# A change to a kernel

A Trainium2 kernel in raw Bass. Each change is traced through the code before it is run; then its result is given, and at the end why.

## The inputs

From the reference program:

~~~python
kernel_name = 'mk_xattn_ffn_d1_seqx_r8_f5a9f1'
~~~

The reference program's inputs, by name, type and shape:

~~~text
x: float32 [16, 256, 128]
ctx_1024: float32 [16, 64, 128]
L0_xattn_Wk: float32 [128, 128]
L0_xattn_Wv: float32 [128, 128]
L0_xattn_bv: float32 [128]
L0_xattn_Wq: float32 [128, 128]
L0_xattn_bq: float32 [128]
L0_xattn_Wo: float32 [128, 128]
L0_xattn_bo: float32 [128]
L0_ffn_Wr: float32 [128, 8]
L0_ffn_br: float32 [8]
L0_ffn_W1: float32 [8, 128, 512]
L0_ffn_b1: float32 [8, 512]
L0_ffn_g1: float32 [8, 512]
L0_ffn_be1: float32 [8, 512]
L0_ffn_W2: float32 [8, 512, 128]
L0_ffn_b2: float32 [8, 128]
L0_ffn_g2: float32 [8, 128]
L0_ffn_be2: float32 [8, 128]
~~~

## The kernel

This version passes the check below. Parts that the changes do not touch are left out, as marked.

~~~python
import concourse.bass as bass
import numpy as np
from concourse import mybir
from contextlib import ExitStack
F32, F16, BF16, U32, I32 = (mybir.dt.float32, mybir.dt.float16, mybir.dt.bfloat16, mybir.dt.uint32,
                            mybir.dt.int32)
ALU = mybir.AluOpType
ACT = mybir.ActivationFunctionType
AX = mybir.AxisListType
class Count:
    def __init__(self, sem):
        self.sem, self.n = sem, 0
    def up(self, ins):
        ins.then_inc(self.sem, 1)
        self.n += 1
def build(nc, A, out):
    P = 128
    B, S, D = A["x"].shape
    KEYS = A["ctx_1024"].shape[1]
    TOKENS = B * S
    TILES = TOKENS // P
    E, _, F = A["L0_ffn_W1"].shape
    K = 2
    FC = F // P
    GT = 4
    GROUPS = TILES // GT
    EPS = 1e-5
    SCALE = float(D) ** -0.5
    CTX_TILES = B * KEYS // P
# ... lines 30 to 39 left out
    FIRST = 2 * GT
    assert GT * P == 2 * S and 2 * KEYS == P
    ctx = ExitStack()
    with ctx:
        def sb(name, shape, dt=F32):
            return ctx.enter_context(nc.sbuf_tensor(name, shape, dt))
        def signal(name):
# ... lines 47 to 52 stand in the diff
        ctx_in = A["ctx_1024"].rearrange("b s d -> (b s) d").rearrange("(i p) d -> p i d", p=P)
        ans_v = answers[TRASH:, :].rearrange("(k p i) d -> p k i d", k=K, p=P)
        ones = sb("ones", [P, P])
        ones16 = sb("ones16", [P, P], F16)
        twos = sb("twos", [P, P])
# ... lines 58 to 64 stand in the diff
        onesb = sb("onesb", [P, P], BF16)
        iota_e = sb("iota_e", [P, GT, E])
        zero_rows = sb("zero_rows", [P, E + SPARE, ROW], F16)
# ... lines 68 to 77 left out
        woT = sb("woT", [P, D + E])
        wkq = sb("wkq", [P, D])
        wkq_st = sb("wkq_st", [P, 6])
        wkq_mv = sb("wkq_mv", [P, 2])
        wvo = sb("wvo", [P, D + E])
        bcol = sb("bcol", [P, 3])
        kb_col = sb("kb_col", [P, TILES])
# ... lines 85 to 90 stand in the diff
        sdT = [sb(f"sdT{n}", [c, P]) for n, c in enumerate((FIRST, TILES - FIRST))]
        rl = [kq[:, n * F // 2:(n + 1) * F // 2].bitcast(F16).rearrange("p (c n) -> p c n", c=FC) for n in range(2)]
        vo = sb("vo", [P, CTX_TILES, D + E])
        wr = sb("wr", [P, E])
        brow = sb("brow", [P, E])
        w1f = sb("w1f", [P, E * F])
        w2f = sb("w2f", [P, E * FC, D])
        w1h, w1l, w2h, w2l = ([sb(f"{name}_{c}", [P, E * P], F16) for c in range(FC)]
                              for name in ("w1h", "w1l", "w2h", "w2l"))
        w1_last = [t[:, :].bitcast(F32) for t in w2h + w2l]
        w2_mean = sb("w2_mean", [P, E * D])
# ... lines 102 to 107 left out
        w2_rows = sb("w2_rows", [2, E * D])
        c2 = sb("c2", [P, E * D])
        g2 = sb("g2", [P, E * D])
# ... lines 111 to 123 stand in the diff
        apart, apart2, within = (sb(name, [P, TILES]) for name in ("apart", "apart2", "within"))
        st = sb("st", [P, GT, 6])
        mv = sb("mv", [P, GT, 2])
# ... lines 127 to 193 left out
        w2_flat = w2f[:, :, :].rearrange("p c d -> p (c d)")
        HG = GROUPS // 2
        ya = [part_c(w1f if g < HG else w2_flat, g % HG, K) for g in range(GROUPS)]
        res = [t[:, :].bitcast(F32).rearrange("p (i d) -> p i d", i=GT) for t in w1h + w1l]
        H = E // 2
# ... lines 199 to 201 left out
        def flat(name):
            return A[name].rearrange("e f -> (e f)")
# ... lines 204 to 209 left out
        def unit(t, n):
            return t[n % FC][:, n // FC * H * P:(n // FC + 1) * H * P].rearrange("p (e f) -> p e f", e=H)
        def unit_in(t, n):
            return t.rearrange("p (e c f) -> p e c f", e=E, c=FC)[:, n // FC * H:(n // FC + 1) * H, n % FC, :]
# ... lines 214 to 234 left out
        def half(t, h):
            return t[:, h * H * D:(h + 1) * H * D]
# ... lines 237 to 244 left out
        base = bank[5][:, 64:64 + GT * E]
# ... lines 246 to 249 left out
        ld_wkq, ld_wv, ld_wo, ld_bq, ld_bvo, ld_br, ld_b1, ld_gb, ld_b2, ld_g2, ld_be2 = (
# ... lines 251 to 255 left out
        ld_w2 = [signal(f"ld_w2_{h}") for h in range(2)]
        s_ones, s_ident, s_zeros, s_const = (signal(n) for n in (
# ... lines 258 to 267 left out
        def from_act(eng, step):
            eng.wait_ge(c_setup, ACT_SETUP.index(step) + 1)
# ... lines 270 to 278 left out
        s_copy = [signal(f"pay_copy{n}") for n in range(2)]
        s_sc = [signal(f"scatter{n}") for n in range(2)]
        q_stat, q_root1, q_root2, q_max, q_sum, q_top, q_pos, q_scale, q_tab, q_gate = (signal(n) for n in (
            "chain_stat", "chain_root1", "chain_root2", "chain_max", "chain_sum", "chain_top", "chain_pos",
            "chain_scale", "chain_tables", "chain_gate"))
        s_gexp = signal("gate_exp")
        s_gate = signal("gates")
        s_diag, s_share, p_share, s_shareT, p_be2, s_be2 = (signal(n) for n in (
# ... lines 287 to 294 stand in the diff
        p_xsT, s_xsT, p_h, s_rh, s_rl, p_y, s_sum, s_s2, s_vv, s_std1, s_u, s_ur, s_st2, s_ag2, s_std2, s_w, \
            s_rs, s_z = (signal(n) for n in (
                "pe_xsT", "xsT", "pe_h", "r_hi", "r_lo", "pe_y", "sum", "square_diag", "var1", "std1",
                "affine", "relu2", "stats2", "aggr2", "std2", "gained", "rstd", "z"))
        s_row = [signal(f"rows{n}") for n in range(NX)]
        s_ans = [signal(f"answer{n}") for n in range(NZ)]
        s_ya = [signal(f"back{g}") for g in range(GROUPS)]
        s_first, q_res, s_res = signal("first_scaled"), signal("chain_combine"), signal("combined")
        s_out = signal("stored")
        def scattered(n):
# ... lines 305 to 317 stand in the diff
        def column(eng, reg, j, width):
            drop = BITS * (j % PACK) + (F // width).bit_length() - 1
            return eng.snap((reg >> drop) & ((E - 1) * width), min_val=0, max_val=(E - 1) * width)
        @block.sync
        def sync(eng):
            for h in range(2):
                tiles = slice(h * CTX_TILES // 2, (h + 1) * CTX_TILES // 2)
                eng.dma_start(cx[:, tiles, :], ctx_in[:, tiles, :]).then_inc(ld_ctx[h], 16)
            eng.dma_start(bcol[:, 0:1], A["L0_xattn_bq"].rearrange("(p o) -> p o", o=1)).then_inc(ld_bq, 16)
# ... lines 327 to 331 left out
            eng.dma_start(gb[0:NB, :], flat("L0_ffn_g1").rearrange("(c p) -> c p", p=P)).then_inc(ld_gb, 16)
            eng.dma_start(gb[NB:2 * NB, :], flat("L0_ffn_be1").rearrange("(c p) -> c p", p=P)).then_inc(ld_gb, 16)
            for h in range(2):
                eng.dma_start(w1f[:, h * H * F:(h + 1) * H * F].rearrange("p (e f) -> p e f", e=H),
                              A["L0_ffn_W1"][h * H:(h + 1) * H].rearrange("e d f -> d e f")).then_inc(ld_w1[h], 16)
                for e_ in range(h * H, (h + 1) * H):
# ... lines 338 to 349 stand in the diff
            for h in range(2):
                eng.wait_ge(ld_w1[h], 16 * (1 + H))
            eng.dma_start(w1f[D - 1:D, :], flat("L0_ffn_b1").rearrange("(o n) -> o n", o=1)).then_inc(ld_b1, 16)
            eng.wait_ge(s_const, 1)
# ... lines 354 to 361 stand in the diff
                eng.dma_start(slots[bass.ds(row, P), :], zero_rows[:, e_, :]).then_inc(s_zero, 16)
            eng.wait_ge(s_tab, 1)
# ... lines 364 to 377 left out
        def gpsimd(eng):
            eng.memset(ones[:, :], 1.0).then_inc(s_ones, 1)
            eng.wait_ge(s_ones, 1)
            eng.affine_select(out=ident[:, :], in_=ones[:, :], compare_op=ALU.is_equal, fill=0.0, base=0,
                              pattern=[[-1, P]], channel_multiplier=1).then_inc(s_ident, 1)
            eng.memset(ones16[:, :], 1.0)
            eng.memset(onesb[:, :], 1.0)
# ... lines 385 to 392 stand in the diff
                eng.memset(pay[n][:, 0, :, D - 1:D], 1.0)
                eng.memset(pay[n][:, 0, :, 2 * D - 1:2 * D], 0.0)
            for n in range(4):
                eng.memset(sd[n][:, :], 1.0)
            for n in range(3):
                eng.memset(rh[n][:, 0:2], 1.0)
                eng.memset(rh[n][:, 2:].rearrange("p (c n) -> p c n", c=FC)[:, :, P:], 1.0)
            eng.iota(iota_e[:, :, :], [[0, GT], [1, E]], base=0, channel_multiplier=0,
# ... lines 401 to 409 left out
            eng.memset(twos[:, :], 2.0).then_inc(s_ones, 1)
            eng.wait_ge(s_ones, 3)
            eng.affine_select(out=ident16[:, :], in_=ones16[:, :], compare_op=ALU.is_equal, fill=0.0, base=0,
                              pattern=[[-1, P]], channel_multiplier=1)
            for n in range(2):
                eng.affine_select(out=square_mask[n][:, 0:P], in_=ones[:, :], compare_op=ALU.is_equal, fill=0.0,
                                  base=0, pattern=[[-1, P]], channel_multiplier=1)
                eng.affine_select(out=square_mask[n][:, P + 1:], in_=twos[:, :], compare_op=ALU.is_equal, fill=0.0,
                                  base=0, pattern=[[-1, P]], channel_multiplier=1)
            eng.wait_ge(s_zeros, 1)
            eng.iota(zero_rows[:, :, 2 * D:].bitcast(U32)[:, :, 0], [[P, E + SPARE]], base=0, channel_multiplier=1)
            eng.affine_select(out=below[:, :], in_=onesb[:, :], compare_op=ALU.is_gt, fill=0.0, base=0,
                              pattern=[[1, P]], channel_multiplier=-1)
            eng.affine_select(out=not_below[:, :], in_=onesb[:, :], compare_op=ALU.is_ge, fill=0.0, base=0,
                              pattern=[[-1, P]], channel_multiplier=1)
            eng.affine_select(out=tri[:, :, :], in_=ones[0:1, 0:E * E].rearrange("p (a b) -> p a b", a=E),
                              compare_op=ALU.is_ge, fill=0.0, base=0, pattern=[[1, E], [-1, E]],
                              channel_multiplier=0).then_inc(s_const, 1)
            for n in range(2):
                c, first = (FIRST, 0) if n == 0 else (TILES - FIRST, FIRST)
                from_act(eng, f"key_bias{n}")
                for b in range(c // 2):
                    of_tile = kb[0:c, first // 2 + b:first // 2 + b + 1, :].to_broadcast([c, 2, KEYS])
                    t = eng.affine_select(out=kb_tile[n][:, 2 * b:2 * b + 2, :], in_=of_tile, compare_op=ALU.is_equal,
                                          fill=0.0, base=-2 * b, pattern=[[-1, 2], [0, KEYS]], channel_multiplier=1)
# ... lines 435 to 462 left out
        def tensor(eng):
            def mm(dst, lhsT, rhs, start=True, stop=True):
                return eng.matmul(dst, lhsT, rhs, start=start, stop=stop)
# ... lines 466 to 473 left out
            def keys(h):
                from_act(eng, "vb" if h else "ctxT0")
                to = bank[7 if h else 4][:, :]
# ... lines 477 to 481 left out
            def sd_rows(n):
                eng.wait_ge(s_sd, n + 1)
                tiles = slice(0, FIRST) if n == 0 else slice(FIRST, TILES)
                if n == 0:
                    from_act(eng, "ctxT0")
                c = tiles.stop - tiles.start
                ends(p_setup, PE_SETUP, f"sdT{n}", done,
# ... lines 489 to 498 stand in the diff
                           n == tiles[-1])
                ends(p_setup, PE_SETUP, f"values{v}", done, t)
# ... lines 501 to 543 left out
            def base_start():
                eng.wait_ge(s_const, 1)
                from_act(eng, "key_bias1")
                mm_beside(base, ones[0:1, :], as_row(region0[0:1, :], GT), True)
            def ranks(g):
                m = mask[g % 2]
                eng.wait_ge(s_mask, g + 1)
                mm_beside(base, below[:, :], m[:, :])
                for d in range(1, GT):
                    t = mm_beside(base[:, d * E:], onesb[:, :], m[:, 0:(GT - d) * E])
                t.then_inc(p_rank, 1)
            def base_next(g):
                m = mask[g % 2]
                eng.wait_ge(s_pos, g + 1)
                mm_beside(base, not_below[:, :], m[:, :])
                for d in range(1, GT):
                    t = mm_beside(base[:, 0:(GT - d) * E], onesb[:, :], m[:, d * E:])
                t.then_inc(p_base, 1)
            def gains():
                eng.wait_ge(ld_gb, 32)
                from_act(eng, "values0")
                ends(p_setup, PE_SETUP, "gains", done,
                     eng.transpose(bank[6][:, 0:2 * NB], gb[:, :], ident[0:2 * NB, 0:2 * NB]))
# ... lines 567 to 573 stand in the diff
                if part == 0:
# ... lines 575 to 581 stand in the diff
                    t = mm(bank[6 + h][0:2, at_d:at_d + D], gm[:, n, :], w2f[:, n, :], False,
# ... lines 583 to 596 stand in the diff
            ends(p_setup, PE_SETUP, "wkq", done, mm(bank[0][:, 0:D], WK, WQ))
            eng.wait_ge(s_ident, 1)
            ctxT(0)
            eng.wait_ge(ld_bq, 16)
            ends(p_setup, PE_SETUP, "key_col", done,
                 mm(bank[1][:, 0:TILES], WK, bcol[:, 0:1].to_broadcast([P, TILES])))
# ... lines 603 to 631 left out
            gains()
            base_start()
# ... lines 634 to 655 stand in the diff
                if n > 2:
                    base_next(n - 2)
                    ranks(n - 1)
                if n < GROUPS - 2:
# ... lines 660 to 680 stand in the diff
                eng.wait_ge(s_row[j % NX], 16 * (j // NX + 1))
                if j >= 2:
                    eng.wait_ge(s_xsT, j - 1)
                to = psX[j % 2][:, 0:P].bitcast(F16)
                for n in range(2):
                    t = eng.transpose(to[:, n * P:(n + 1) * P], xs[j % NX][:, n * D:(n + 1) * D], ident16[:, :])
                t.then_inc(p_xsT, 1)
            def up(j):
                addresses(j)
                hi, lo = xsT[j % 2][:, 0:P], xsT[j % 2][:, P:2 * P]
                eng.wait_ge(s_xsT, j + 1)
                if j >= 3:
                    eng.wait_ge(s_rl, j - 2)
                for c in range(FC):
                    dst = psH[j % 3][:, c * P:(c + 1) * P]
                    wh, wl = (chunk(t, j, c) for t in (w1h, w1l))
                    mm(dst, wh, hi, True, False)
                    mm(dst, wh, lo, False, False)
                    t = mm(dst, wl, hi, False, True)
                t.then_inc(p_h, 1)
# ... lines 701 to 742 left out
            for g in range(GROUPS):
                to = psX[g // HG][0:GT * E, g % HG * P:(g % HG + 1) * P]
# ... lines 745 to 751 left out
            for g in range(GROUPS):
# ... lines 753 to 756 left out
                mm(bank[2 + g % 6][:, :], shareT[:, g * P:(g + 1) * P], be2_diag[:, :]).then_inc(p_be2, 1)
        @block.scalar
        def scalar(eng):
            def copy(dst, src):
                return eng.activation(dst, src, ACT.Copy)
# ... lines 762 to 773 left out
                setup(f"sdT{n}", sdT[n][:, :], bank[2][0:sdT[n].shape[0], 256:256 + P])
            def values(v):
# ... lines 776 to 782 stand in the diff
            def root1_guess(n):
                tiles = slice(0, FIRST) if n == 0 else slice(FIRST, TILES)
                eng.wait_ge(s_var1, n + 1)
                root_guess(ve1[:, tiles], y1[:, tiles], s_guess1)
# ... lines 787 to 789 left out
            def xT_copy(g):
# ... lines 791 to 793 left out
                copy(xT[g % 2][:, :], bank[0][:, :]).then_inc(s_xT, 1)
            def probs(g):
# ... lines 796 to 798 left out
                for i in range(GT):
                    n, to = g * GT + i, by_place(i)
                    t = eng.activation(ex[:, to, :], bank[1][:, i * KEYS:(i + 1) * KEYS], ACT.Exp, bias=nmax[:, i:i + 1],
                                       scale=rstd1[:, n:n + 1], accum_out=psum_[:, to:to + 1])
                t.then_inc(s_prob, 1)
            def pT_copy(g):
                eng.wait_ge(p_pT, g + 1)
                if g >= 1:
                    eng.wait_ge(p_attn, g)
                copy(pT[:, :, :], bank[2][:, 0:2 * P].rearrange("p (q k) -> p q k", q=2)).then_inc(s_pT, 1)
# ... lines 809 to 814 left out
            def xt_(g):
# ... lines 816 to 819 left out
                for i in range(GT):
                    t = eng.activation(xt[:, i, :], x2[:, g * GT + i, 0:D], ACT.Identity, bias=nmr2[:, i:i + 1],
                                       scale=rstd2[:, i:i + 1])
                t.then_inc(s_xt, 1)
            def pay_hi(g):
# ... lines 825 to 827 left out
                if g == 0:
                    eng.wait_ge(s_const, 1)
                copy(pay[g % 2][:, 0, :, 0:D - 1], xt[:, :, 0:D - 1]).then_inc(s_hi, 1)
                copy(pay[g % 2][:, :, :, 2 * D:2 * D + 2].bitcast(U32)[:, :, :, 0],
                     home_row[:, :, g * GT:(g + 1) * GT]).then_inc(s_home, 1)
            def square_sum(col, src, room, c):
                eng.activation(room[c][:, :].rearrange("p (e f) -> p e f", e=E), of_chunk(src, c), ACT.Square,
                               accum_out=ss[:, col * FC + c:col * FC + c + 1]).then_inc(s_ss, 1)
            def w_down(n):
                eng.wait_ge(s_w2c, (n // FC + 1) * H)
                eng.activation(unit(w2h, n), unit_in(w2_flat, n), ACT.Copy, scale=sc[:, 1:2]).then_inc(s_w2h, 1)
            def w_up(n):
                eng.activation(unit(w1h, n), unit_in(w1f[:, :], n), ACT.Copy, scale=sc[:, 0:1]).then_inc(s_w1h, 1)
# ... lines 841 to 852 stand in the diff
            eng.dma_start(WO, A["L0_xattn_Wo"]).then_inc(ld_wo, 16)
            eng.dma_start(WV, A["L0_xattn_Wv"]).then_inc(ld_wv, 16)
            eng.dma_start(bcol[:, 1:2], A["L0_xattn_bv"].rearrange("(p o) -> p o", o=1)).then_inc(ld_bvo, 16)
            eng.dma_start(bcol[:, 2:3], A["L0_xattn_bo"].rearrange("(p o) -> p o", o=1)).then_inc(ld_bvo, 16)
            eng.dma_start(brow[:, :], row1("L0_ffn_br").to_broadcast([P, E])).then_inc(ld_br, 16)
            eng.wait_ge(s_ones, 2)
            eng.activation(gs[0:1, 0:1], ones[0:1, 0:1], ACT.Exp).then_inc(c_exp, 1)
# ... lines 860 to 877 left out
            for n in range(1, GROUPS + 1):
# ... lines 879 to 881 left out
                    probs(n)
                if n > 2:
# ... lines 884 to 889 stand in the diff
                    xT_copy(n + 1)
# ... lines 891 to 908 stand in the diff
                    square_sum(1, w2_flat, w1h, c)
                if n == min(UP_SQUARES):
                    eng.wait_ge(ld_b1, 16)
# ... lines 912 to 925 stand in the diff
            def turn_copy(j):
                eng.wait_ge(p_xsT, j + 1)
                if j >= 2:
                    eng.wait_ge(p_h, j - 1)
                copy(xsT[j % 2][:, :], psX[j % 2][:, 0:P].bitcast(F16)).then_inc(s_xsT, 1)
# ... lines 931 to 953 left out
            def std2(j):
# ... lines 955 to 957 left out
                eng.activation(sd2(j), mv2[j % 4][:, 1:2], ACT.Sqrt, bias=epsS[:, 1:2]).then_inc(s_std2, 1)
            def scaled(j):
# ... lines 960 to 962 left out
                eng.activation(z[j % NZ], w_[j % 3], ACT.Copy, scale=rs2(j)).then_inc(s_z, 1)
# ... lines 964 to 970 left out
            for p in range(SLOT_TILES + LAG2):
# ... lines 972 to 985 left out
                if p == SLOT_TILES + 1:
                    for h in range(2):
                        eng.wait_ge(p_share, h + 1)
                        eng.wait_ge(s_zero, 16 * (E + 1))
                        copy(shareT[:, h * HG * P:(h + 1) * HG * P], psX[h][0:GT * E, :]).then_inc(s_shareT, 1)
# ... lines 991 to 1001 left out
        def vector(eng):
            stat, root1, root2, smx, sums, tops, poss, scl, tabs, gat = (Count(q) for q in (
                q_stat, q_root1, q_root2, q_max, q_sum, q_top, q_pos, q_scale, q_tab, q_gate))
            def wkq_centred():
                wkq_ = Count(q_wkq)
                from_pe(eng, "wr_mean")
                eng.scalar_tensor_tensor(out=ident_wr[:, D:], in0=bank[6][:, 256:256 + E], scalar=-1.0 / D, in1=wr[:, :],
                                         op0=ALU.mult, op1=ALU.add).then_inc(c_wrc, 1)
# ... lines 1010 to 1030 left out
            def var1_(n):
                tiles = slice(0, FIRST) if n == 0 else slice(FIRST, TILES)
# ... lines 1033 to 1040 left out
                eng.scalar_tensor_tensor(out=ve1[:, tiles], in0=within[:, tiles], scalar=1.0 / D, in1=apart2[:, tiles],
                                         op0=ALU.mult, op1=ALU.add).then_inc(s_var1, 1)
            def root1_(n):
                tiles = slice(0, FIRST) if n == 0 else slice(FIRST, TILES)
# ... lines 1045 to 1052 left out
                eng.tensor_tensor(dev1[:, tiles], v, r, ALU.mult).then_inc(s_sd, 1)
                root1.up(eng.tensor_scalar(nrstd1[:, tiles], r, -1.0, None, ALU.mult))
            def max_(g):
# ... lines 1056 to 1062 left out
                eng.tensor_tensor(nmax[:, :], smax[:, :], nrstd1[:, g * GT:(g + 1) * GT], ALU.mult).then_inc(s_smax, 1)
            def normed(g):
                eng.wait_ge(s_prob, g + 1)
                sums.up(eng.reciprocal(rsum[:, :], psum_[:, :]))
                if g >= 1:
                    eng.wait_ge(p_pT, g)
                eng.wait_ge(q_sum, sums.n)
                eng.tensor_tensor(prob[:, :, :], ex[:, :, :], per_key(rsum[:, :]), ALU.mult).then_inc(s_norm, 1)
            def stats2(g):
# ... lines 1072 to 1082 left out
                eng.tensor_scalar(ve2[:, :], mv[:, :, 1], EPS, None, ALU.add).then_inc(s_var, 1)
# ... lines 1084 to 1105 left out
            def pay_lo(g):
                p = pay[g % 2]
                if g == 0:
                    eng.wait_ge(s_const, 1)
# ... lines 1110 to 1144 left out
            def gains():
                from_pe(eng, "gains")
                scl.up(eng.tensor_copy(gbT[:, :], bank[6][:, 0:2 * NB]))
                eng.tensor_scalar(gm[:, :, 0], bank[6][:, 0:NB], 1.0 / F, None, ALU.mult)
                eng.tensor_copy(gm[:, :, 1], bank[6][:, NB:2 * NB]).then_inc(s_gm, 1)
                eng.wait_ge(q_scale, scl.n)
                scl.up(eng.tensor_reduce(gmax[:, :], g1c[:, :], AX.X, ALU.max, apply_absolute_value=True))
                eng.wait_ge(q_scale, scl.n)
# ... lines 1153 to 1179 stand in the diff
                eng.tensor_tensor(cols(w1f, e_)[0:D - 1, :], cols(w1f, e_)[0:D - 1, :], w1_last[e_][0:D - 1, :],
                                  ALU.subtract).then_inc(s_w1x, 1)
            def w_centred(e_):
# ... lines 1183 to 1189 stand in the diff
                                                 in1=w2_mean[:, e_ * D:(e_ + 1) * D], op0=ALU.mult, op1=ALU.subtract)
                t.then_inc(s_w2c, 1)
            def w_down_lo(n):
                eng.wait_ge(s_w2h, n + 1)
                eng.scalar_tensor_tensor(out=unit(w2l, n), in0=unit_in(w2_flat, n), scalar=sc[:, 1:2], in1=unit(w2h, n),
                                         op0=ALU.mult, op1=ALU.subtract).then_inc(s_w2l, 1)
            def w_up_lo(n):
                eng.wait_ge(s_w1h, n + 1)
                eng.scalar_tensor_tensor(out=unit(w1l, n), in0=unit_in(w1f[:, :], n), scalar=sc[:, 0:1], in1=unit(w1h, n),
                                         op0=ALU.mult, op1=ALU.subtract).then_inc(s_w1l, 1)
            def tables():
                end = base[0:1, 0:E]
# ... lines 1202 to 1237 stand in the diff
                tabs.up(eng.tensor_scalar(sb_[:, :], sx[:, :], float(REGION), None, ALU.mult))
                eng.wait_ge(q_tab, tabs.n)
                eng.tensor_copy(packed[:, :], packf[:, :])
                tabs.up(eng.scalar_tensor_tensor(out=sa[:, :], in0=sa[:, :], scalar=float(P), in1=sb_[:, :],
                                                 op0=ALU.mult, op1=ALU.add))
# ... lines 1243 to 1247 left out
            def gates():
# ... lines 1249 to 1253 left out
                eng.tensor_tensor(gate[:, 1, :], ge_[:, :], gate[:, 0, :], ALU.mult).then_inc(s_gate, 1)
            def shares_():
                eng.wait_ge(s_gate, 1)
                for k in range(K):
                    by_expert = gate[:, k, :].rearrange("p (g i a) -> p g i a", g=GROUPS, a=1)
                    t = eng.tensor_tensor(shares[:, k, :, :, :], oh[:, :, k, :, :],
                                          by_expert.to_broadcast([P, GROUPS, GT, E]), ALU.mult)
                gat.up(t)
                eng.wait_ge(q_gate, gat.n)
# ... lines 1263 to 1274 stand in the diff
            var1_(0)
            root1_(0)
            stats1(2)
# ... lines 1278 to 1280 left out
            normed(0)
# ... lines 1282 to 1285 left out
            eng.wait_ge(s_const, 1)
            for n in range(1, GROUPS + 1):
                if 2 < n < GROUPS:
                    max_(n)
                stats2(n - 1)
# ... lines 1291 to 1313 stand in the diff
                weights(n, 3)
                if n == 1:
# ... lines 1316 to 1321 stand in the diff
            regs = [pack_reg(eng, q) for q in range(PACKS)]
            off = {}
            def r_lo(j):
# ... lines 1325 to 1327 left out
                eng.scalar_tensor_tensor(out=rl[j % 2][:, :, :], in0=psH[j % 3][:, :].rearrange("p (c n) -> p c n", c=FC),
                                         scalar=0.0, in1=rh_all(j), op0=ALU.max, op1=ALU.subtract).then_inc(s_rl, 1)
            def square_sums(j):
# ... lines 1331 to 1333 left out
                eng.tensor_tensor_reduce(squares[:, :], psY[j % 3][:, D:D + 2 * P + 1], square_mask[j % 2][:, :], 1.0, 0.0,
                                         ALU.mult, ALU.add, s2[j % 4][:, :]).then_inc(s_s2, 1)
# ... lines 1336 to 1339 left out
            def affine(j):
# ... lines 1341 to 1343 left out
                eng.scalar_tensor_tensor(out=u[j % 3], in0=psY[j % 3][:, 0:D], scalar=rs1(j),
                                         in1=c2[:, bass.ds(off[j], D)], op0=ALU.mult, op1=ALU.add).then_inc(s_u, 1)
# ... lines 1346 to 1353 left out
            def gained(j):
# ... lines 1355 to 1357 left out
                eng.scalar_tensor_tensor(out=w_[j % 3], in0=ur[j % 3], scalar=mv2[j % 4][:, 0:1],
                                         in1=g2[:, bass.ds(off[j], D)], op0=ALU.subtract, op1=ALU.mult).then_inc(s_w, 1)
# ... lines 1360 to 1416 left out
~~~

## The check

Each version is built for the chip and then run in the instruction-level simulator with its race detector on. The run must end, and the outputs must be finite and agree with the reference within bounds. A version can fail by a data race, a semaphore race, a deadlock, NaN or inf, wrong values, a read of memory that it has not written, or a refusal by the build. The simulator fills memory that was never written with NaN and refuses most reads of bytes that still belong to an earlier tile. The race detector takes semaphore waits and drains, with what follows from them, as order. Queue order serves between TensorE's matmuls and transposes, except in the row-tile case below; on another engine it does not order a compute instruction's write after an earlier compute instruction's read, whatever the distance. It also counts as data races, when nothing orders them, two engines on one PSUM bank and 32-partition quadrant, reads included; two matmuls from different row tiles of one tiling mode into one bank and quadrant; and two Pool instructions in which different Q7 cores both read or both write the same 16 partitions, the cores being counted from each operand's start partition. A wait on an engine's compute instruction covers its earlier compute instructions. Most reads of SBUF or PSUM bytes last written under another tensor's name are refused, padding included.

## Change 1, to the kernel above

~~~diff
--- before.py
+++ after.py
@@ -47,6 +47,7 @@
             return ctx.enter_context(nc.semaphore(name))
         bank = [ctx.enter_context(nc.psum_tensor(f"bank{i}", [P, 512], F32)) for i in range(8)]
         slots = nc.dram_tensor("slot_rows", (E * REGION + SPARE * P, ROW), F16).ap()
+        w2_sums = nc.dram_tensor("w2_sums", (2, E * D), F32).ap()
         answers = nc.dram_tensor("answers", (TRASH + K * TOKENS, D), F32).ap()
         x_in = A["x"].rearrange("b (p q) d -> p b (q d)", q=2)
         out_v = out.rearrange("b (p q) d -> p b q d", q=2)
@@ -58,7 +59,6 @@
         ident_wr = sb("ident_wr", [P, D + E])
         ident = ident_wr[:, 0:P]
         ident16 = sb("ident16", [P, P], F16)
-        pick_row = sb("pick_row", [2, 2, P])
         second = sb("second", [1, 2])
         below = sb("below", [P, P], BF16)
         not_below = sb("not_below", [P, P], BF16)
@@ -85,6 +85,8 @@
         vb_row = sb("vb_row", [1, D + E])
         kq = sb("kq", [P, CTX_TILES * P])
         kb = sb("kb", [TILES, B, KEYS])
+        ident_sc = [wkq[:, :], woT[:, 0:P]]
+        minus16 = twos[:, 0:P // 2].bitcast(F16)
         kb_room = sb("kb_room", [P, (TILES - FIRST) * KEYS])
         kb_tile = [sb("kb_tile0", [FIRST, FIRST, KEYS]),
                    kb_room[0:TILES - FIRST, :].rearrange("p (i k) -> p i k", k=KEYS)]
@@ -111,13 +113,11 @@
         be2_diag = sb("be2_diag", [GT * E, GT * D])
         ss = sb("ss", [P, 2 * FC + 1])
         gmax = sb("gmax", [P, 1])
-        total = sb("total", [P, 2 * FC + 1])
         bound = sb("bound", [P, 2])
         top_exp = sb("top_exp", [P, 2])
         half_exp = sb("half_exp", [P, 2], U32)
         sc_exp = sb("sc_exp", [P, 2], U32)
         sc = sb("sc", [P, 2])
-        sc2 = sb("sc2", [P, 2])
         squared = sb("squared", [P, 2])
         epsS = sb("epsS", [P, 2])
         st1a = sb("st1a", [P, TILES, 6])
@@ -287,8 +287,9 @@
             "be2_diag", "shares", "pe_shares", "sharesT", "pe_offsets", "offsets"))
         s_gm, s_ss, s_ss3, p_tot, s_tot, s_scale, s_w1x = (signal(n) for n in (
             "gains", "square_sums", "gain_square", "pe_totals", "totals", "scale", "w1_less_last"))
-        p_rows, s_rows_, p_mean, s_mean, p_off, s_c2 = (signal(n) for n in (
-            "pe_w2_rows", "w2_rows", "pe_w2_mean", "w2_mean", "pe_offset", "c2"))
+        p_rows, s_rows_, st_sums, ld_off, s_c2, p_low, s_low = (signal(n) for n in (
+            "pe_w2_rows", "w2_rows", "w2_sums", "ld_offset", "c2", "pe_low", "low_copied"))
+        ld_mean = [signal(f"ld_mean{h}") for h in range(2)]
         s_w2c, s_w2h, s_w2l, s_w1h, s_w1l = (signal(n) for n in (
             "w2_centred", "w2_hi", "w2_lo", "w1_hi", "w1_lo"))
         s_tail, s_tab, s_zero = signal("tails"), signal("tables"), signal("zeroed")
@@ -305,13 +306,15 @@
             return 16 * K * GT * (n // 2 + 1)
         def answered(j):
             return 16 * (j // NZ + 1)
-        LESS_LAST = {2: (0, 1, 2, 3), 3: (4, 5, 6, 7)}
-        CENTRE = {4: (None, None, None, 0), 5: (1, 2, None, 3), 6: (None, None, 4, 5), 7: (6, None, 7, None)}
-        UP_LO = {6: (0, None, None, None), 7: (None, 1, None, 2), 8: (3, 4, 5, 6)}
+        NONE = ((),) * 4
+        LESS_LAST = {2: ((0,), (), (), (1, 2, 3, 4)), 3: ((), (), (), (5, 6, 7))}
+        CENTRE = {4: ((), (), (), (0,)), 5: ((), (1,), (2,), (3,)), 6: ((), (), (4,), (5,)), 7: ((6,), (), (7,), ())}
+        UP_LO = {7: ((), (3,), (), ()), 8: ((4,), (5,), (), ())}
         DOWN_SQUARES = {2: (0, 1), 3: (2, 3)}
         UP_SQUARES = {3: (0,), 4: (1, 2, 3)}
-        UP_HI = {5: (0,), 6: (1, 2, 3, 4, 5), 7: (6, 7)}
-        DOWN_HI = {7: (0, 1, 2), 8: (3, 4, 5, 6, 7)}
+        UP_HI = {5: (0, 1, 2), 6: (3, 4, 5, 6), 7: (7,)}
+        DOWN_HI = {7: (0, 1), 8: (2, 3, 4, 5, 6, 7)}
+        UP_BY_PE, DOWN_BY_PE = 3, 6
         block = ctx.enter_context(nc.Block())
         def pack_reg(eng, q):
             return eng.value_load(packed[0:1, q:q + 1], min_val=0, max_val=F * ((1 << (BITS * PACK)) - 1))
@@ -338,12 +341,6 @@
                     eng.dma_start(w1_last[e_], A["L0_ffn_W1"][e_, D - 1:D, :].to_broadcast([P, F])
                                   ).then_inc(ld_w1[h], 16)
             eng.dma_start(b2row[:, :], flat("L0_ffn_b2").rearrange("(o n) -> o n", o=1)).then_inc(ld_b2, 16)
-            for h in range(2):
-                eng.dma_start(w2f[:, h * H * FC:(h + 1) * H * FC, :],
-                              A["L0_ffn_W2"][h * H:(h + 1) * H].rearrange("e (c p) d -> p (e c) d", p=P)
-                              ).then_inc(ld_w2[h], 16)
-            eng.dma_start(g2[:, :], flat("L0_ffn_g2").rearrange("(o n) -> o n", o=1).to_broadcast([P, E * D])
-                          ).then_inc(ld_g2, 16)
             eng.wait_ge(s_diag, 1)
             for i in range(GT):
                 eng.dma_start(be2_diag[i * E:(i + 1) * E, i * D:(i + 1) * D], A["L0_ffn_be2"]).then_inc(ld_be2, 16)
@@ -354,8 +351,25 @@
             eng.dma_start(slots[E * REGION:, :].rearrange("(n p) r -> p n r", p=P), zero_rows[:, E:, :]
                           ).then_inc(s_zero, 16)
             for g in range(GROUPS):
+                if g in (3, 5):
+                    h = g // 4
+                    eng.wait_ge(s_rows_, h + 1)
+                    eng.dma_start(half(w2_sums, h), half(w2_rows, h)).then_inc(st_sums, 16)
+                    eng.wait_ge(st_sums, 16 * (h + 1))
+                    eng.dma_start(half(w2_mean, h), half(w2_sums[0:1, :], h).to_broadcast([P, H * D])
+                                  ).then_inc(ld_mean[h], 16)
                 eng.wait_ge(s_lo, g + 1)
                 eng.dma_start(pay[g % 2][:, 1, :, 0:2 * D], pay[g % 2][:, 0, :, 0:2 * D]).then_inc(s_copy[g % 2], 16)
+                if g in (3, 5):
+                    eng.dma_start(half(c2, h), half(w2_sums[1:2, :], h).to_broadcast([P, H * D])).then_inc(ld_off, 16)
+                if g > 0:
+                    continue
+                for h in range(2):
+                    eng.dma_start(w2f[:, h * H * FC:(h + 1) * H * FC, :],
+                                  A["L0_ffn_W2"][h * H:(h + 1) * H].rearrange("e (c p) d -> p (e c) d", p=P)
+                                  ).then_inc(ld_w2[h], 16)
+                eng.dma_start(g2[:, :], flat("L0_ffn_g2").rearrange("(o n) -> o n", o=1).to_broadcast([P, E * D])
+                              ).then_inc(ld_g2, 16)
             eng.wait_ge(s_tail, 1)
             for e_ in range(E):
                 row = eng.value_load(tail[0:1, e_:e_ + 1], min_val=e_ * REGION, max_val=e_ * REGION + TOKENS)
@@ -385,8 +399,6 @@
             eng.memset(guess0[:, :], 0.5 * LN2 * (BIAS - 0.043)).then_inc(s_ones, 1)
             for n in range(2):
                 eng.memset(second[:, n:n + 1], float(n))
-                eng.affine_select(out=pick_row[:, n, :], in_=ones[0:2, :], compare_op=ALU.is_equal, fill=0.0,
-                                  base=-n, pattern=[[0, P]], channel_multiplier=1)
             eng.memset(be2_diag[:, :], 0.0).then_inc(s_diag, 1)
             eng.memset(zero_rows[:, :, :], 0.0).then_inc(s_zeros, 1)
             for n in range(2):
@@ -489,10 +501,10 @@
                      eng.transpose(bank[2][0:c, 256:256 + P], dev1[:, tiles], ident[:, :]))
             def values(v):
                 tiles = range(3 * v, min(3 * v + 3, CTX_TILES))
-                from_act(eng, ("vb", "keys1", "values0")[v])
+                from_act(eng, ("vb", "keys1", "values1")[v])
                 if v == 2:
-                    eng.wait_ge(s_gm, 1)
-                to = bank[6 + v % 2][:, 0:len(tiles) * (D + E)]
+                    eng.wait_ge(s_tot, 1)
+                to = bank[7 if v == 1 else 6][:, 0:len(tiles) * (D + E)]
                 mm(to, ones[0:1, :], repeat(vb_row[:, :], len(tiles)), stop=False)
                 for c, n in enumerate(tiles):
                     t = mm(to[:, c * (D + E):(c + 1) * (D + E)], cxT[:, n * P:(n + 1) * P], wvo[:, :], False,
@@ -567,7 +579,7 @@
             def totals():
                 eng.wait_ge(s_ss, 2 * FC)
                 eng.wait_ge(s_ss3, 1)
-                eng.wait_ge(s_mean, 1)
+                eng.wait_ge(s_rows_, 1)
                 mm(bank[6][:, 0:2 * FC + 1], ones[:, :], ss[:, :]).then_inc(p_tot, 1)
             def w_rows(h, part):
                 first = h * H * FC
@@ -575,7 +587,8 @@
                     eng.wait_ge(ld_b2, 16)
                     eng.wait_ge(s_gm, 1)
                     eng.wait_ge(ld_w2[h], 16)
-                    from_act(eng, "values2")
+                    if h:
+                        from_act(eng, "values1")
                     mm(bank[6 + h][0:2, :], second[:, :], half(b2row, h), stop=False)
                 for n in range(first + part * H * FC // 2, first + (part + 1) * H * FC // 2):
                     at_d = (n // FC) % H * D
@@ -583,14 +596,24 @@
                            n % (H * FC) == H * FC - 1)
                 if part:
                     t.then_inc(p_rows, 1)
-            def w_mean(h):
-                eng.wait_ge(s_rows_, h + 1)
-                mm(bank[6 + h][:, :], pick_row[:, 0, :], half(w2_rows, h)).then_inc(p_mean, 1)
-            def w_offset(h):
-                if h == 0:
-                    eng.wait_ge(s_tot, 1)
-                eng.wait_ge(s_mean, h + 1)
-                mm(bank[6 + h][:, :], pick_row[:, 1, :], half(w2_rows, h)).then_inc(p_off, 1)
+            def low_to(k):
+                if k == 0:
+                    from_act(eng, "values2")
+                elif k == 1:
+                    eng.wait_ge(s_rows_, 2)
+                else:
+                    eng.wait_ge(s_low, k - 1)
+                return bank[6 + k % 2][:, :]
+            def up_low(n):
+                to = low_to(n)
+                eng.wait_ge(s_w1h, n + 1)
+                mm(to, ident_sc[0], unit_in(w1f[:, :], n), stop=False)
+                mm(to, minus16, unit(w1h, n), False).then_inc(p_low, 1)
+            def down_low(n):
+                to = low_to(UP_BY_PE + n)
+                eng.wait_ge(s_w2h, n + 1)
+                mm(to, ident_sc[1], unit_in(w2_flat, n), stop=False)
+                mm(to, minus16, unit(w2h, n), False).then_inc(p_low, 1)
             eng.wait_ge(s_ones, 1)
             eng.wait_ge(ld_wkq, 48)
             ends(p_setup, PE_SETUP, "wr_mean", done, mm(bank[6][:, 256:256 + E], ones[:, :], wr[:, :]))
@@ -634,22 +657,19 @@
             xT_(2)
             skip(1)
             for n in range(1, GROUPS + 1):
-                if n == 2:
-                    base_next(0)
-                if n <= 2:
-                    ranks(n - 1)
+                if n == 1:
+                    ranks(0)
                 if n < GROUPS:
                     probT(n)
-                    if n == 3:
-                        from_act(eng, "values2")
+                    if n in (3, 6):
+                        from_act(eng, f"values{n // 3}")
                     attend(n)
                 if n == 1:
                     sd_rows(1)
                     from_act(eng, "keys1")
-                if n in (4, 6):
-                    w_mean(n // 5)
-                if n == 5:
-                    totals()
+                if n == 2:
+                    base_next(0)
+                    ranks(1)
                 if n < GROUPS - 1:
                     score_bias(n + 1)
                     score_of(n + 1, range(GT))
@@ -660,21 +680,31 @@
                     xT_(n + 2)
                 if n < GROUPS - 1:
                     skip(n + 1)
-                if n == 1:
+                if n == 2:
                     values(1)
+                if n == 3:
+                    w_rows(0, 0)
+                    w_rows(0, 1)
+                if n == 4:
+                    totals()
+                    w_rows(1, 0)
+                if n == 5:
+                    w_rows(1, 1)
                     values(2)
-                if n in (2, 3):
-                    w_rows(0, n - 2)
-                if n in (4, 5):
-                    w_rows(1, n - 4)
-                if n in (6, 7):
-                    w_offset(n - 6)
+                if n == 6:
+                    up_low(0)
+                if n == 7:
+                    up_low(1)
+                    up_low(2)
             base_next(GROUPS - 1)
+            for n in range(DOWN_BY_PE):
+                down_low(n)
             eng.wait_ge(s_gate, 1)
             eng.wait_ge(s_tab, 1)
-            eng.wait_ge(s_w1l, E)
-            eng.wait_ge(s_w2l, E)
-            eng.wait_ge(s_c2, 2)
+            eng.wait_ge(s_low, UP_BY_PE + DOWN_BY_PE)
+            eng.wait_ge(s_w1l, E - UP_BY_PE)
+            eng.wait_ge(s_w2l, E - DOWN_BY_PE)
+            eng.wait_ge(s_c2, 1)
             regs = [pack_reg(eng, q) for q in range(PACKS)]
             off = {}
             def turn(j):
@@ -776,7 +806,7 @@
                 tiles = slice(3 * v, min(3 * v + 3, CTX_TILES))
                 n = tiles.stop - tiles.start
                 setup(f"values{v}", vo[:, tiles, :],
-                      bank[6 + v % 2][:, 0:n * (D + E)].rearrange("p (c d) -> p c d", c=n))
+                      bank[7 if v == 1 else 6][:, 0:n * (D + E)].rearrange("p (c d) -> p c d", c=n))
             def root_guess(v, y_, sem):
                 eng.activation(y_, v.bitcast(U32), ACT.Exp, bias=guess0[:, 0:1], scale=-0.5 * LN2 / (1 << MANTISSA)
                                ).then_inc(sem, 1)
@@ -841,12 +871,21 @@
             def w_rows_copy(h):
                 eng.wait_ge(p_rows, h + 1)
                 copy(half(w2_rows, h), bank[6 + h][0:2, :]).then_inc(s_rows_, 1)
-            def w_mean_copy(h):
-                eng.wait_ge(p_mean, h + 1)
-                copy(half(w2_mean, h), bank[6 + h][:, :]).then_inc(s_mean, 1)
-            def c2_copy(h):
-                eng.wait_ge(p_off, h + 1)
-                eng.activation(half(c2, h), bank[6 + h][:, :], ACT.Copy, scale=sc[:, 1:2]).then_inc(s_c2, 1)
+            def c2_scaled():
+                eng.wait_ge(ld_off, 32)
+                eng.activation(c2[:, :], c2[:, :], ACT.Copy, scale=sc[:, 1:2]).then_inc(s_c2, 1)
+            def scaled_ident():
+                eng.wait_ge(s_const, 1)
+                for n in range(2):
+                    eng.activation(ident_sc[n], ident[:, :], ACT.Copy, scale=sc[:, n:n + 1])
+                eng.activation(minus16, ident16[:, :], ACT.Copy, scale=-1.0)
+            def low_copy(k, dst):
+                eng.wait_ge(p_low, k + 1)
+                copy(dst, bank[6 + k % 2][:, :].rearrange("p (e f) -> p e f", e=H)).then_inc(s_low, 1)
+            def w_up_low(n):
+                low_copy(n, unit(w1l, n))
+            def w_down_low(n):
+                low_copy(UP_BY_PE + n, unit(w2l, n))
             eng.dma_start(WK, A["L0_xattn_Wk"]).then_inc(ld_wkq, 16)
             eng.dma_start(WQ, A["L0_xattn_Wq"]).then_inc(ld_wkq, 16)
             eng.dma_start(wr[:, :], A["L0_ffn_Wr"]).then_inc(ld_wkq, 16)
@@ -884,6 +923,8 @@
                     root2_guess(n - 1)
                 if n == 1:
                     keys(1)
+                if n in (3, 6):
+                    values(n // 3)
                 if n in (4, 6):
                     w_rows_copy(n // 5)
                 if n < GROUPS - 1:
@@ -891,18 +932,16 @@
                 if 2 < n < GROUPS:
                     pT_copy(n)
                 xt_(n - 1)
+                if n == 2:
+                    pT_copy(2)
                 pay_hi(n - 1)
-                if n <= 2:
-                    pT_copy(n)
-                if n in (4, 6):
-                    w_mean_copy(n // 5)
+                if n == 1:
+                    pT_copy(1)
                 if n < GROUPS:
                     x2_copy(n)
                 if n == 1:
                     sd_rows(1)
                 if n == 2:
-                    values(1)
-                    values(2)
                     eng.wait_ge(ld_w2[0], 16)
                     eng.wait_ge(ld_w2[1], 16)
                 for c in DOWN_SQUARES.get(n, ()):
@@ -912,14 +951,21 @@
                     eng.wait_ge(s_w1x, E)
                 for c in UP_SQUARES.get(n, ()):
                     square_sum(0, w1f[:, :], w1l, c)
-                if n in (7, 8):
-                    c2_copy(n - 7)
                 if n == min(UP_HI):
                     eng.wait_ge(s_scale, 1)
+                    scaled_ident()
+                if n == 7:
+                    w_up_low(0)
+                    c2_scaled()
+                if n == 8:
+                    w_up_low(1)
+                    w_up_low(2)
                 for e_ in UP_HI.get(n, ()):
                     w_up(e_)
                 for e_ in DOWN_HI.get(n, ()):
                     w_down(e_)
+            for n in range(DOWN_BY_PE):
+                w_down_low(n)
             eng.wait_ge(q_gate, 1)
             eng.activation(ge_[:, :], gd[:, :], ACT.Exp).then_inc(s_gexp, 1)
             eng.activation(gs[:, 0:1], ones[:, 0:1], ACT.Sqrt).then_inc(s_gexp, 1)
@@ -1153,27 +1199,22 @@
                 eng.tensor_tensor(ss[:, 2 * FC:2 * FC + 1], gmax[:, :], gmax[:, :], ALU.mult).then_inc(s_ss3, 1)
             def weight_scale():
                 eng.wait_ge(p_tot, 1)
-                eng.tensor_copy(total[:, :], bank[6][:, 0:2 * FC + 1]).then_inc(s_tot, 1)
-                eng.wait_ge(s_tot, 1)
-                scl.up(eng.tensor_reduce(squared[:, :], total[:, 0:2 * FC].rearrange("p (n c) -> p n c", c=FC), AX.X,
+                scl.up(eng.tensor_reduce(squared[:, :], bank[6][:, 0:2 * FC].rearrange("p (n c) -> p n c", c=FC), AX.X,
                                          ALU.add))
                 eng.wait_ge(q_scale, scl.n)
-                eng.tensor_copy(bound[:, 0:1], squared[:, 0:1])
-                scl.up(eng.tensor_tensor(bound[:, 1:2], squared[:, 1:2], total[:, 2 * FC:2 * FC + 1], ALU.mult))
+                scl.up(eng.tensor_tensor(squared[:, 1:2], squared[:, 1:2], bank[6][:, 2 * FC:2 * FC + 1], ALU.mult))
                 eng.wait_ge(q_scale, scl.n)
-                scl.up(eng.tensor_scalar(bound[:, :], bound[:, :], 1e-24, 1e36, ALU.max, ALU.min))
-                eng.wait_ge(q_scale, scl.n)
+                eng.tensor_scalar(bound[:, :], squared[:, :], 1e-24, 1e36, ALU.max, ALU.min).then_inc(s_tot, 1)
+                eng.wait_ge(s_tot, 1)
                 scl.up(eng.tensor_scalar(half_exp[:, :], bound[:, :].bitcast(U32), MANTISSA + 1, None,
                                          ALU.logical_shift_right))
                 eng.wait_ge(q_scale, scl.n)
-                eng.wait_ge(s_const, 1)
                 scl.up(eng.tensor_tensor(sc_exp[:, :], top_exp[:, :], half_exp[:, :], ALU.subtract))
                 eng.wait_ge(q_scale, scl.n)
                 scl.up(eng.tensor_scalar(sc[:, :].bitcast(U32), sc_exp[:, :], MANTISSA, None, ALU.logical_shift_left))
                 eng.wait_ge(q_scale, scl.n)
-                scl.up(eng.tensor_tensor(sc2[:, :], sc[:, :], sc[:, :], ALU.mult))
-                eng.wait_ge(q_scale, scl.n)
-                eng.tensor_scalar(epsS[:, :], sc2[:, :], EPS, None, ALU.mult).then_inc(s_scale, 1)
+                eng.scalar_tensor_tensor(out=epsS[:, :], in0=sc[:, :], scalar=EPS, in1=sc[:, :], op0=ALU.mult, op1=ALU.mult
+                                         ).then_inc(s_scale, 1)
             def w_less_last(e_):
                 if e_ % H == 0:
                     eng.wait_ge(ld_w1[e_ // H], 16 * (1 + H))
@@ -1183,7 +1224,7 @@
                 eng.wait_ge(q_scale, 1)
                 eng.wait_ge(s_ss, FC)
                 eng.wait_ge(p_rows, e_ // H + 1)
-                eng.wait_ge(s_mean, e_ // H + 1)
+                eng.wait_ge(ld_mean[e_ // H], 16)
                 for c in range(FC):
                     n = e_ * FC + c
                     t = eng.scalar_tensor_tensor(out=w2f[:, n, :], in0=w2f[:, n, :], scalar=g1c[:, n:n + 1],
@@ -1202,36 +1243,29 @@
                 eng.wait_ge(p_base, GROUPS)
                 eng.tensor_copy(tail[:, :], end).then_inc(s_tail, 1)
                 tabs.up(eng.tensor_tensor(cnt[:, :], end, region0[0:1, :], ALU.subtract))
-                w_up_lo(7)
                 eng.wait_ge(q_tab, tabs.n)
                 tabs.up(eng.tensor_scalar(cnti[:, :], cnt[:, :], float(P - 1), None, ALU.add))
-                w_down_lo(0)
+                w_up_lo(6)
                 eng.wait_ge(q_tab, tabs.n)
                 tabs.up(eng.tensor_scalar(nti[:, :], cnti[:, :], P.bit_length() - 1, None, ALU.arith_shift_right))
-                w_down_lo(1)
                 eng.wait_ge(q_tab, tabs.n)
                 tabs.up(eng.tensor_copy(ntf[:, :], nti[:, :]))
-                w_down_lo(2)
                 eng.wait_ge(q_tab, tabs.n)
                 tabs.up(eng.tensor_tensor(ntri[:, :, :], tri[:, :, :], as_row(ntf[:, :], E), ALU.mult))
-                w_down_lo(3)
                 eng.wait_ge(q_tab, tabs.n)
                 tabs.up(eng.tensor_reduce(cum[:, :], ntri[:, :, :], AX.X, ALU.add))
-                w_down_lo(4)
+                w_up_lo(7)
                 eng.wait_ge(q_tab, tabs.n)
                 tabs.up(eng.tensor_tensor(full[:, :, :], as_row(cum[:, :], N_TAB),
                                           slot_no[:, :].rearrange("p (j a) -> p j a", a=1).to_broadcast([1, N_TAB, E]),
                                           ALU.is_le))
-                w_down_lo(5)
                 eng.wait_ge(q_tab, tabs.n)
                 eng.tensor_reduce(sx[:, :], full[:, :, :], AX.X, ALU.add)
                 tabs.up(eng.tensor_tensor(fulln[:, :, :], full[:, :, :], as_row(ntf[:, :], N_TAB), ALU.mult))
-                w_down_lo(6)
                 eng.wait_ge(q_tab, tabs.n)
                 eng.scalar_tensor_tensor(out=smin[:, :], in0=sx[:, :], scalar=float(E - 1),
                                          in1=digit[:, :, :].rearrange("p a k -> p (a k)"), op0=ALU.min, op1=ALU.mult)
                 tabs.up(eng.tensor_reduce(sfirst[:, :], fulln[:, :, :], AX.X, ALU.add))
-                w_down_lo(7)
                 eng.wait_ge(q_tab, tabs.n)
                 eng.tensor_reduce(packf[:, :], smin[:, :].rearrange("p (a k) -> p a k", k=PACK), AX.X, ALU.add)
                 eng.tensor_tensor(sa[:, :], slot_no[:, :], sfirst[:, :], ALU.subtract)
@@ -1263,12 +1297,12 @@
                 eng.tensor_tensor(shares[:, 0, :, :, :], shares[:, 0, :, :, :], shares[:, 1, :, :, :], ALU.add
                                   ).then_inc(s_share, 1)
             def weights(n, place):
-                if n in LESS_LAST:
-                    w_less_last(LESS_LAST[n][place])
-                if CENTRE.get(n, (None,) * 4)[place] is not None:
-                    w_centred(CENTRE[n][place])
-                if UP_LO.get(n, (None,) * 4)[place] is not None:
-                    w_up_lo(UP_LO[n][place])
+                for e_ in LESS_LAST.get(n, NONE)[place]:
+                    w_less_last(e_)
+                for e_ in CENTRE.get(n, NONE)[place]:
+                    w_centred(e_)
+                for e_ in UP_LO.get(n, NONE)[place]:
+                    w_up_lo(e_)
             wkq_centred()
             stats1(0)
             stats1(1)
@@ -1291,23 +1325,24 @@
                 weights(n, 0)
                 if 2 < n < GROUPS:
                     normed(n)
+                if n == 5:
+                    weight_scale()
                 if n <= 2:
                     max_(n)
                 for k in range(7):
                     root2_(k, n - 1)
                 logits(n - 1)
                 logits_bias(n - 1)
+                if n == 2:
+                    normed(2)
                 top_max(n - 1)
                 weights(n, 1)
                 top_index(n - 1)
                 top_hot(n - 1)
                 top_mask(n - 1)
-                if n <= 2:
-                    normed(n)
                 if n == 1:
+                    normed(1)
                     root1_(1)
-                if n == 5:
-                    weight_scale()
                 pay_lo(n - 1)
                 weights(n, 2)
                 pos_(n - 1)
@@ -1316,6 +1351,8 @@
                     gains()
             tables()
             gate_diff()
+            for n in range(DOWN_BY_PE, E):
+                w_down_lo(n)
             gates()
             shares_()
             eng.wait_ge(ld_g2, 16)
~~~

### Trace

1. Hunks in order.
   - A DRAM tensor `w2_sums` [2, E*D] is added. `pick_row`, `total` and `sc2` are removed.
   - `ident_sc` aliases `wkq` and `woT[:, 0:P]`; `minus16` is an F16 view of `twos`.
   - `s_mean`, `p_mean` and `p_off` go. `st_sums`, `ld_off`, `p_low`, `s_low` and `ld_mean[2]` come.
   - The schedule tables change; `UP_BY_PE, DOWN_BY_PE = 3, 6`.
   - Sync loads `w2f` and `g2` after payload 0, and at g = 3 and 5 it stores the row sums and broadcasts them back.
   - PE: `values` uses banks 6, 7, 6; `w_rows`, `totals` and `values` move; `up_low`/`down_low` use banks 6 and 7.
   - ACT: copies move; `scaled_ident`, `c2_scaled` and the low copies are new.
   - DVE: `weight_scale` is shortened and moved; `normed`, `w_up_lo` and `w_down_lo` move.

2. Sizes. From `GT * P == 2 * S`, `2 * KEYS == P` and HG/FC use: P = D = 128, S = 256, KEYS = 64. The tables give E = 8, H = 4, FC = 4, GROUPS = 8, so B = 16 and CTX_TILES = 8. `values` covers tiles 0-2, 3-5 and 6-7. A group holds two batches, one context tile, so group 3 first needs `values1` and group 6 first needs `values2`. `if n in (3, 6): from_act(eng, f"values{n // 3}")` matches this.

3. Counts. LESS_LAST gives 1+4+3 = 8, meeting `s_w1x` E. CENTRE gives 0; 1, 2, 3; 4, 5; 6, 7. UP_HI covers 0-7, DOWN_HI 0-7. DVE lows: `w_up_lo` 3; 4, 5; then 6, 7 in `tables`, five in all, which is `E - UP_BY_PE`. `w_down_lo` 6, 7 gives two, which is `E - DOWN_BY_PE`. ACT low copies number 3+6 = 9, as PE waits. `s_c2` rises once, and PE waits for 1.

4. Bank 6. Are its uses ordered? `gains` is read by DVE, ending in `s_gm`; `w_rows(0, 0)` waits `s_gm` 1. ACT reads the rows, `s_rows_` 1; `totals` waits that. DVE reads the totals twice; the following `bound` instruction raises `s_tot`, and both reads were waited on through `q_scale`. `values(2)` waits `s_tot`, and `up_low(0)` waits `values2`. Then k = 2 waits `s_low` 1, k = 3 waits 2, and k = 8 waits 7: each is the copy two places back, on the same bank. Bank 6 is ordered throughout.

5. Bank 7. `keys1` is copied before `values(1)` through `from_act`. `w_rows(1, 0)` has `from_act(eng, "values1")`. That group stays open from PE trip 4 to 5, where the intervening work shown uses other banks. `up_low(1)` waits `s_rows_` 2. The final `s_low` 9 wait closes both banks before the expert phase.

6. Deadlock at g = 3? Sync waits `s_rows_` 1, from `w_rows_copy(0)` early in ACT trip 4, which waits `p_rows` 1 from the end of PE trip 3. PE trip 3 needs `values1` (early in ACT trip 3), `normed(3)`, ranks from DVE trip 3's `top_mask(2)`, and `ld_w2[0]`. That load follows `s_lo` 1, raised in DVE trip 1, and nothing there needs W2. ACT trip 3 waits `s_w1x` 8 at the end of DVE trip 3; the printed DVE work there needs ACT results placed before that wait. DVE's `w_centred(0)` at the end of trip 4 waits `ld_mean[0]`, from that same sync step. No loop appears.

7. Trips 4 to 6. `totals` in PE trip 4 needs all eight squares, ended by ACT trip 4, whose `x2_copy(4)` needs only the earlier `attend(4)`. `weight_scale` in DVE trip 5 follows `normed(5)`, so PE's `probT(5)` is not held. PE trip 5 issues `values(2)` after `s_tot`. ACT trip 6 takes `values2`, then `w_rows_copy(1)`, before `pay_hi(5)`; sync at g = 5 waits `s_rows_` 2 before `s_lo` 6. DVE reaches `w_centred(4)` after `pay_lo(5)`, and it needs `p_rows` 2 and `ld_mean[1]`, both produced without it. This chain ends.

8. The tail. `up_low(0)` in PE trip 6 needs `s_w1h` 1 from ACT trip 5. ACT trip 7 copies it, then waits `ld_off` 32, reached after sync's g = 5 payload. `up_low(2)` needs `s_low` 1 from ACT trip 7. ACT trip 8 takes lows 1 and 2, then `w_down` 2-7; units 4-7 need `s_w2c` 8, from DVE trip 7. `down_low(0)` needs `s_low` 2 and `s_w2h` 1. `base_next(7)` needs `s_pos` 8 from DVE trip 8, whose `w_up_lo(5)` needs `s_w1h` 6 from ACT trip 6. All progress.

9. Early reordering. PE trip 1 runs `ranks(0)` before `probT(1)`; DVE runs `top_mask(0)` before `normed(1)`. ACT defers `pT_copy(1)` past `xt_(0)` and `pay_hi(0)`, which want `root2_`, earlier on DVE. In trip 2, `normed(2)` precedes `top_mask(1)`; PE runs `probT(2)` before `ranks(1)`, and ACT runs `xt_(1)` before `pT_copy(2)`. The producer orders agree.

10. New aliases. Does anything still read `wkq`, `woT` or `twos` when ACT writes them in trip 5? `wkq` and `woT` feed the key and `wvo` setup, whose ACT copies are done by then; their exact reading lines are left out. `twos` is read by Pool before `s_const`, which `scaled_ident` waits for. `minus16` is 64 F32 columns, thus 128 F16 columns, still under the name `twos`. PE's `s_w1h` wait covers the earlier `scaled_ident` writes.

11. Low-part arithmetic. `ident_sc[0]` is diag(sc), so the group yields sc*w1 - w1h, what `w_up_lo` computes. Operands are [128, 4, 128], 512 F32, one bank; fp32 with fp32, then F16 with F16, the first matmul starting the group. `w1f` is final: ACT waited `ld_b1` and `s_w1x`. `w2f` is final through `s_w2c`. The w2h/w2l bytes of `w1_last` are free after `s_w1x`; the w1h/w1l square scratch is free through `s_scale`.

12. DRAM round trip. `half(w2_sums, h)` is stored after `s_rows_`, and sync waits `st_sums` 16*(h+1) before reading, as the Trainium skill demands of a DMA that reads another's output. Row 0 becomes the mean and row 1 the offset, as `pick_row` chose; `second` is [0, 1], so `b2` enters row 1 only. Both halves of `c2` land before ACT scales it, through the full count 32. The second store touches columns 512-1023 only. After `h = g // 4` the `c2` DMA uses 0 then 1, and the inner `for h` runs only at g = 0.

13. `weight_scale`. Its `tensor_tensor` takes one PSUM input only, within the PSUM rule the Trainium skill gives. The dropped `s_const` wait stands before the DVE loop already. `epsS` = sc*EPS*sc equals the old value up to rounding. `w_centred` still waits `s_ss` FC, and the first four increments are the W2 squares. `values1` and `values2` keep their relative order, so the setup counts hold as far as shown.

14. Weighing. No fault was found. The riskiest new access is ACT overwriting `wkq` and `woT` with scaled identities: PE's read side is closed by `eng.wait_ge(s_w1h, n + 1)`, the earlier readers by the completed setup copies. What remains is risk in unprinted lines. The forecast is that the version passes.

Verdict before the run: it passes the check (chance of passing: 83 in 100).

### Result

The version passed the check. It also gave the right result on a Trainium2 chip.

## Why change 1 passed

A near version deadlocked:

~~~text
DeadlockException: Deadlock detected!
simulate(): machine quiescent with 16 timeline(s) still parked — deadlock:
  Core 0: PE is stuck at I-2536 (TensorLoad, kernel.py:320): c2 (Sem192) is 1 and must be >= 2. Everything found on this core that adds to
~~~

From that version to this one:

~~~diff
--- before.py
+++ after.py
@@ -705,5 +705,5 @@
             eng.wait_ge(s_w1l, E - UP_BY_PE)
             eng.wait_ge(s_w2l, E - DOWN_BY_PE)
-            eng.wait_ge(s_c2, 2)
+            eng.wait_ge(s_c2, 1)
             regs = [pack_reg(eng, q) for q in range(PACKS)]
             off = {}
~~~

The easiest place to break was the PE gate before the expert phase, because the offset's route changed. Two `c2_copy(h)` calls, each raising `s_c2`, became one `c2_scaled()`, which scales all of `c2` in one activation and ends in a single `.then_inc(s_c2, 1)`. It is called only under `if n == 7:`, so the semaphore can never pass 1. `eng.wait_ge(s_c2, 1)` matches that count.

The near version kept `eng.wait_ge(s_c2, 2)`. Its message fits the one differing line: PE stuck at I-2536 with `c2` at 1 and `must be >= 2`. The TensorLoad named there is likely the first `value_load` of `pack_reg`, which follows these waits. The other engines then starve behind PE.

One increment is enough for the data: `c2_scaled` first waits `ld_off` 32, so both broadcast halves have landed, and the one activation writes both. The neighbouring counts match too: 3 + 6 = 9 `s_low` copies, 5 units on `s_w1l`, 2 on `s_w2l`.

The rule is the code's: a wait may not exceed the increments that exist. The message confirms it.

The trace in hindsight. Step 3 decided it: "`s_c2` rises once, and PE waits for 1" is exactly the count on which the near version hung. Step 12 adds that both halves land before the scaling, through `ld_off` 32.

Step 10 rests on left-out lines for the earlier readers of `wkq` and `woT`, and step 13 for the order of the setup steps; step 6 covers only the printed DVE work. The pass settles these for the check's run, and the chip gave the right result as well.

To carry over. When several per-half copies with one increment each are merged into a single instruction, recount that semaphore's increments over the whole kernel and compare every wait on it; then check that the merged instruction itself waits for all the halves.
